# A change to a kernel

A Trainium2 kernel in raw Bass. Each change is traced through the code before it is run; then its result is given, and at the end why.

## The inputs

From the reference program:

~~~python
kernel_name = 'mk_prb_d1_jaxref_r8_b3a478'
_drawn_inputs = setup_inputs
def setup_inputs(seed: int=0):
    np.random.seed(seed)
    _w = jnp.asarray
    def _L0_attn_setup():
        import jax, jax.numpy as jnp
        import numpy as np
        B, N, D_MODEL, H, D_HEAD = (1, 256, 128, 16, 64)
        A0, A1, LIM = (1.0, 1.0, 1.0)
        def _fastmax_causal_p1(q, k, v):
            qn = jnp.max(jnp.linalg.norm(q, axis=-1), axis=-1)[..., None, None]
            kn = jnp.max(jnp.linalg.norm(k, axis=-1), axis=-1)[..., None, None]
            q = LIM * q / qn
            k = LIM * k / kn
            n = q.shape[2]
            kv = jnp.cumsum(k[..., :, None] * v[..., None, :], axis=2)
            num = A0 * jnp.cumsum(v, axis=2) + A1 * jnp.einsum('bhnd,bhnde->bhne', q, kv)
            ksum = jnp.cumsum(k, axis=2)
            den = A0 * jnp.arange(1, n + 1, dtype=q.dtype) + A1 * jnp.einsum('bhnd,bhnd->bhn', q, ksum)
            return num / den[..., None]
        key = jax.random.key(seed)
        ks = jax.random.split(key, 6)
        s = 1.0 / np.sqrt(D_MODEL).astype(np.float32)
        return {'X': jax.random.normal(ks[0], (B, N, D_MODEL), jnp.float32), 'Wq': jax.random.normal(ks[1], (H * D_HEAD, D_MODEL), jnp.float32) * s, 'Wk': jax.random.normal(ks[2], (H * D_HEAD, D_MODEL), jnp.float32) * s, 'Wv': jax.random.normal(ks[3], (H * D_HEAD, D_MODEL), jnp.float32) * s, 'Wo': jax.random.normal(ks[4], (D_MODEL, H * D_HEAD), jnp.float32) * s, 'bo': jnp.zeros((D_MODEL,), jnp.float32)}
    _L0_attn_in = _L0_attn_setup()
    def _L0_ffn_setup():
        import jax, jax.numpy as jnp
        import numpy as np
        NUM_EXPERTS = 8
        TOP_K = 2
        B, T, D, F = (4, 256, 128, 352)
        key = jax.random.key(seed)
        ks = jax.random.split(key, 5)
        return {'x': jax.random.normal(ks[0], (B, T, D), dtype=jnp.float32), 'router_w': jax.random.normal(ks[1], (D, NUM_EXPERTS), dtype=jnp.float32) * 0.02, 'gate_proj': jax.random.normal(ks[2], (NUM_EXPERTS, D, F), dtype=jnp.float32) * 0.02, 'up_proj': jax.random.normal(ks[3], (NUM_EXPERTS, D, F), dtype=jnp.float32) * 0.02, 'down_proj': jax.random.normal(ks[4], (NUM_EXPERTS, F, D), dtype=jnp.float32) * 0.02}
    _L0_ffn_in = _L0_ffn_setup()
    _d = {'L0_attn_X': _L0_attn_in['X'], 'L0_attn_Wq': _L0_attn_in['Wq'], 'L0_attn_Wk': _L0_attn_in['Wk'], 'L0_attn_Wv': _L0_attn_in['Wv'], 'L0_attn_Wo': _L0_attn_in['Wo'], 'L0_attn_bo': _L0_attn_in['bo'], 'L0_ffn_router_w': _L0_ffn_in['router_w'], 'L0_ffn_gate_proj': _L0_ffn_in['gate_proj'], 'L0_ffn_up_proj': _L0_ffn_in['up_proj'], 'L0_ffn_down_proj': _L0_ffn_in['down_proj']}
    _x0 = _d['L0_attn_X']
    _d['L0_attn_X'] = jax.random.normal(jax.random.fold_in(jax.random.key(seed), 1), (8, 1024, 128), dtype=_x0.dtype)
    del _x0
    return _d
def setup_inputs(seed=0):
    import zlib
    import numpy as np
    out = dict(_drawn_inputs(seed))
    spreads = {'L0_attn_bo': (0.0, 0.42)}
    factors = {'L0_ffn_router_w': 8.0,
     'L0_ffn_gate_proj': 8.0,
     'L0_ffn_up_proj': 8.0,
     'L0_ffn_down_proj': 8.0,
     'L0_attn_Wq': 8.0,
     'L0_attn_Wk': 8.0}
    for name, (base, spread) in spreads.items():
        noise = np.random.default_rng([zlib.crc32(name.encode()), seed]).standard_normal(out[name].shape)
        drawn = base * np.exp(spread * noise) if base else spread * noise
        out[name] = jnp.asarray(drawn.astype(out[name].dtype))
    for name, factor in factors.items():
        out[name] = (out[name] * factor).astype(out[name].dtype)
    return out
~~~

## The kernel

This version passes the check below. Parts that the changes do not touch are left out, as marked.

~~~python
import numpy as np
import concourse.bass as bass
from concourse import mybir
from contextlib import ExitStack
B, N, D = 8, 1024, 128
H, DH = 16, 64
E, F = 8, 352
P = 128
C = B * N // P
CB = N // P
HP = H // 2
NCP = CB // 2
SUB = 2 * CB
V1 = DH + 1
K2 = 2
TILES = K2 * C + E
TAIL = 10
CAP = B * N + P
SLOTS = E * CAP + TAIL * P
ROW = D + 4
DST, WGT = D, D + 1
SPARE = E + TAIL
RT = 8
OB = 4
FT = 3
# ... lines 26 to 31 stand in the diff
    i32 = mybir.dt.int32
    ALU, ACT, AX = mybir.AluOpType, mybir.ActivationFunctionType, mybir.AxisListType
    xs_d = nc.dram_tensor("sorted_tokens", (SLOTS, ROW), f32, kind="Internal").ap()
    ys_d = nc.dram_tensor("expert_rows", (K2 * B * N + SPARE * P, D), f32, kind="Internal").ap()
    ctx = ExitStack()
    with ctx:
        at = [nc.sbuf_base]
        def place(name, shape, dt=f32, size=4):
            n = size
            for d in shape[1:]:
                n *= d
            t = nc.alloc_sbuf_tensor_at(name, shape, dt, offset=at[0])
            at[0] += -(-n // 32) * 32
            return t
        at[0] = -(-at[0] // 32) * 32
        xa = place("xa", [P, C, D])
        ident = place("ident", [P, P])
# ... lines 49 to 51 left out
        before, ones = place("before", [P, P], bf16, 2), place("ones", [P, P], bf16, 2)
# ... lines 53 to 61 left out
        iop, dump = place("iop", [P, 1]), place("dump", [P, RT], i32)
# ... lines 63 to 83 left out
        VC = place("VC", [P, 2, HP, V1], bf16, 2)
# ... lines 85 to 89 left out
        xTh, xTl = place("xTh", [P, NCP, 2, P], f32r), place("xTl", [P, NCP, 2, P], f32r)
# ... lines 91 to 112 left out
        assert at[0] <= over_x
        at[0] = over_x
# ... lines 115 to 121 stand in the diff
        aT = place("aT", [P, 2, FT, P])
        yt = place("yt", [P, RT, D])
# ... lines 124 to 129 left out
        blank = place("blank", [P, TAIL, ROW])
# ... lines 131 to 142 left out
        blank2 = place("blank2", [P, E, ROW])
        at[0] = shared
        er = place("er", [P, OB, K2, CB, D])
        ot = place("ot", [P, OB, CB, D])
        end4 = at[0]
        assert max(end_att, end4) <= nc.sbuf_usable_end, (end_att, end4, nc.sbuf_usable_end)
        bank = [ctx.enter_context(nc.psum_tensor(f"bank{n}", [P, 512], f32)) for n in range(NB)]
        sems = {}
# ... lines 151 to 163 stand in the diff
        e_xh, e_xs, e_L, e_f, e_sq, e_mx, e_xsr, e_vcf, e_vc, e_R, e_c, e_rk, e_kn, e_A, e_st, e_rd, e_num, e_v, e_nT, e_y = (
            sem(f"e_{n}") for n in ("xh", "xs", "L", "f", "sq", "mx", "xsr", "vcf", "vc", "R", "c", "rk", "kn", "A", "st",
                                    "rd", "num", "v", "nT", "y"))
        e_n1 = sem("e_n1")
        s_mx, s_croot, s_mm, s_exp, s_rows = sem("s_mx"), sem("s_croot"), sem("s_mm"), sem("s_exp"), sem("s_rows")
        e_q0, e_q, r_slot, r_pad = sem("e_q0"), sem("e_q"), sem("r_slot"), sem("r_pad")
        c_m = [sem("c_m0"), sem("c_m1")]
        c_out = [[sem(f"c_out{k}{s}") for s in range(2)] for k in range(K2)]
        s_blank = sem("s_blank")
# ... lines 173 to 192 stand in the diff
            return slice(DH * n, DH * n + DH)
        def rank_at(b):
            return 3 if b < B - 1 else 1
        def uses_x(G):
            return [("x", G)]
# ... lines 198 to 209 left out
        def uses_D(g):
            return [("D", g, t, hg) for hg in range(2) for t in range(1 if g % CB == CB - 1 else 2)]
# ... lines 212 to 215 left out
        def psum_order():
            for j in range(2):
                yield from uses_x(j)
            for j in range(NCP):
                yield from uses_fills(j, 0)
# ... lines 221 to 227 stand in the diff
                yield from uses_fills(j, 1)
                yield from uses_norm(j, 0)
            yield from uses_V(0)
            yield from uses_norm(3, 1)
            yield from uses_V(1)
# ... lines 233 to 237 left out
            for g in range(C):
                b, c = g // CB, g % CB
                G, more = NCP * (b + 1) + c // 2, b < B - 1
# ... lines 241 to 243 left out
                if c == CB - 1 and more:
# ... lines 245 to 247 left out
                    yield from uses_norm(G, 1)
                    yield ("O", g - 1)
                    yield from uses_T(g)
                    yield ("C", b + 1)
                    yield from uses_D(g + 1)
# ... lines 253 to 270 stand in the diff
                    yield from uses_S(g + 1)
                if c < CB - 2:
                    yield from uses_S(g + 2)
                if c == rank_at(b):
                    yield ("R", b)
                if more:
                    if c > 0:
                        yield from uses_norm(G - 1 + c % 2, 1 - c % 2)
# ... lines 279 to 284 stand in the diff
        AT = {job: n for n, job in enumerate(JOBS)}
        def pbank(*job):
            return bank[AT[job] % NB]
        def st_no(b, c, t, hg):
            return (4 * CB - 2) * b + 4 * c + 2 * t + hg + 1
        FREED = {
# ... lines 291 to 299 left out
            "D": lambda g, t, hg: (e_st, st_no(g // CB, g % CB, t, hg)),
            "N": lambda g, hg, par: (e_num, 4 * g + 2 * hg + par + 1),
# ... lines 302 to 307 stand in the diff
            if n >= 0:
                s, v = FREED[JOBS[n][0]](*JOBS[n][1:])
                pe.wait_ge(s, v)
        block = ctx.enter_context(nc.Block())
        @block.sync
        def _(sp):
            sp.dma_start(xa[:, 0:CB, :], x[0]).then_inc(x_in[0], 16)
            sp.dma_start(wraw[:, 0:H * DH], wkq[:, 0:H * DH]).then_inc(w_in[0], 16)
            sp.dma_start(wraw[:, H * DH:2 * H * DH], wkq[:, H * DH:2 * H * DH]).then_inc(w_in[1], 16)
            sp.dma_start(rwf[:], rw).then_inc(w_in[2], 16)
            sp.dma_start(xa[:, CB:2 * CB, :], x[1]).then_inc(x_in[1], 16)
            sp.dma_start(wvraw[:], wv).then_inc(w_in[3], 16)
            sp.dma_start(WoT[:], wo).then_inc(w_in[4], 16)
            sp.dma_start(bob[:], bo.rearrange("(a d) -> a d", a=1).broadcast_to([P, D])).then_inc(w_in[4], 16)
            for n in range(2, B):
                sp.dma_start(xa[:, n * CB:(n + 1) * CB, :], x[n]).then_inc(x_in[n], 16)
            sp.wait_ge(s_blank, 2)
            sp.dma_start(xs_d[E * CAP:SLOTS, :].rearrange("(t p) d -> p t d", p=P), blank[:]).then_inc(z_tail, 16)
            sp.wait_ge(a_n, 2 * B * NCP)
            sp.dma_start(gu[:], gate_up_w).then_inc(f_w, 16)
            sp.wait_ge(f_dz, 1)
            sp.dma_start(dn[:, 0:2], down_head).then_inc(f_dn, 16)
            sp.dma_start(dn[0:F - 2 * P, 2], down_tail).then_inc(f_dn, 16)
# ... lines 331 to 338 stand in the diff
                row = sp.snap(tile_reg[r % 2], min_val=0, max_val=SLOTS - P)
                sp.dma_start(xt[:, r, :], xs_d[bass.ds(row, P), :]).then_inc(f_xt[r], 16)
            load_tile(0, 0)
# ... lines 342 to 366 stand in the diff
                               base=0, pattern=[[-1, P]], channel_multiplier=1).then_inc(s_const, 1)
            pool.wait_ge(s_wl, 2)
            for t, v in ((blank[:], 0.0), (psel[:], 0.0), (sel[:], 0.0), (tri[:], 1.0), (before[:], 1.0), (ones[:], 1.0),
                         (onesf[:], 1.0), (first[:], 1.0),
                         (xsr[:], 0.0), (pre[:, 0:1], 0.0), (vaug[:, :, :, :, DH:V1], 1.0), (xn[:, :, D:ROW], 0.0)):
# ... lines 372 to 391 left out
            pool.iota(dump[:], pattern=[[P, RT]], base=K2 * B * N, channel_multiplier=1).then_inc(s_late, 1)
# ... lines 393 to 397 left out
            for n in range(6):
                pool.affine_select(out=sel[:], in_=sel[:], compare_op=ALU.not_equal, fill=1.0,
# ... lines 400 to 413 stand in the diff
            def scatter(g, k):
                pool.indirect_dma_start(xs_d, bass.IndirectOffsetOnAxis(ap=slot[:, g % XR, k:k + 1], axis=0),
# ... lines 416 to 422 left out
            for b in range(B):
                pool.wait_ge(r_slot, b + 1)
                if b == 0:
                    pool.wait_ge(z_tail, 16)
                if b == B - 1:
                    pool.wait_ge(a_N, 2 * (b * CB + 1) + 2)
                    pool.memset(blank2[:], 0.0).then_inc(s_blank, 1)
                    pool.wait_ge(s_blank, 3)
                    pool.iota(blank2[:, :, DST], pattern=[[P, E]], base=K2 * B * N, channel_multiplier=1,
                              allow_small_or_imprecise_dtypes=True).then_inc(s_blank, 1)
                    pool.iota(iot[:], pattern=[[1, TILES + 2]], base=0, channel_multiplier=0,
                              allow_small_or_imprecise_dtypes=True).then_inc(s_blank, 1)
                    pool.wait_ge(s_blank, 5)
# ... lines 436 to 442 stand in the diff
                    put_meta(g, 0)
                    scatter(g, 0)
# ... lines 445 to 447 left out
            pool.wait_ge(a_V, 2 * C)
            pool.memset(dn[:, FT - 1], 0.0).then_inc(f_dz, 1)
            for k in range(K2):
# ... lines 451 to 477 stand in the diff
            start_ahead(act, (f_yt, 1), spare=2)
            def batch_root(b):
                act.wait_ge(s_stat, b + 1)
                act.activation(tr[:], tv[:], ACT.Sqrt).then_inc(s_sqrt, 1)
            def normalise(g):
                b = g // CB
                act.wait_ge(s_rs, b + 1)
                if b >= 2:
                    act.wait_ge(c_out[1][g % 2], 16 * ((g - XR) // 2 + 1))
                act.activation(xn[:, g % XR, 0:D], xa[:, g, :], ACT.Identity,
                               scale=rstd[:, g % XR:g % XR + 1], bias=nmr[:, g % XR:g % XR + 1]).then_inc(n_xn, 1)
            def x_hi(G):
                act.wait_ge(a_x, G + 1)
                act.activation(xTh[:, G % NCP].rearrange("p c i -> p (c i)"), pbank("x", G)[:, 0:2 * P], ACT.Copy).then_inc(e_xh, 1)
            def square(G, f):
# ... lines 493 to 496 left out
                src = ks if f < 4 else qs
                act.activation(sq[:, f % 4], src[:, G % NCP, 2 * (f % 4):2 * (f % 4) + 2, :].rearrange("p h i -> p (h i)"),
                               ACT.Square).then_inc(e_sq, 1)
            def keys_out(g):
                act.wait_ge(a_KT, g + 1)
                for par in range(2):
                    act.activation(kn[:, par].rearrange("p h e -> p (h e)"), pbank("KT", g, par)[:], ACT.Copy).then_inc(e_kn, 1)
            def values_out(g):
                for par in range(2):
                    act.wait_ge(a_V, 2 * g + par + 1)
                    act.activation(vaug[:, g % 2, par, :, 0:DH], pbank("V", g, par)[:].rearrange("p (h e) -> p h e", e=DH),
                                   ACT.Copy).then_inc(e_v, 1)
            def heads_out(g):
                for h in range(2):
                    act.wait_ge(a_T, 2 * g + h + 1)
                    act.activation(numT[:, 4 * h:4 * h + 4, :].rearrange("p h i -> p (h i)"), pbank("T", g, h)[:],
                                   ACT.Copy).then_inc(e_nT, 1)
# ... lines 514 to 523 left out
            def weights_hi(n):
                act.wait_ge(w_in[n // 2], 16)
                act.activation(Wh[:, 512 * n:512 * n + 512], wraw[:, 512 * n:512 * n + 512], ACT.Copy).then_inc(s_wh, 1)
# ... lines 527 to 536 left out
            act.activation(rwh[:], rwf[:], ACT.Copy).then_inc(s_wh, 1)
# ... lines 538 to 540 left out
            for n in range(2):
                act.activation(Wvh[:, 512 * n:512 * n + 512], wvraw[:, 512 * n:512 * n + 512], ACT.Copy).then_inc(s_wvh, 1)
            for j in range(NCP):
                for f in range(4):
# ... lines 545 to 554 stand in the diff
            scale_root(0)
            values_out(1)
            keys_out(0)
            scale_q(0, 0)
# ... lines 559 to 564 stand in the diff
                if c > 0:
                    heads_out(g - 1)
                if c == CB - 1 and more:
                    if b < B - 2:
                        normalise(CB * (b + 2))
# ... lines 570 to 576 left out
                    keys_out(g + 2)
# ... lines 578 to 589 stand in the diff
                if g + 2 < C:
# ... lines 591 to 597 left out
                if c in (1, 3, 4) and more:
                    n = c + 1 if c < 4 else c + 2
                    normalise(CB * (b + 1) + n)
                    normalise(CB * (b + 1) + n + 1)
# ... lines 602 to 625 stand in the diff
                    tile_hi(i + 1, 1 - s)
                    act.wait_ge(f_g, ev(1, i))
                    act.wait_ge(f_act, ev(1, i - 2))
                    act.activation(sl[:, s, :], bank[1 + s][:, 0:F], ACT.Silu).then_inc(f_sl, 1)
# ... lines 630 to 644 stand in the diff
                links[0] += 1
                ins.then_inc(s_chain, 1)
                dve.wait_ge(s_chain, links[0])
# ... lines 648 to 653 left out
            def chunk_stats(g):
                if g % CB == 0:
                    dve.wait_ge(x_in[g // CB], 16)
                dve.bn_stats(bns[:, g % CB, :], xa[:, g, :]).then_inc(s_bs, 1)
            def batch_stats(b):
                dve.wait_ge(s_bs, CB * (b + 1))
                for c in range(CB):
                    links[0] += 1
                    dve.bn_aggr(mv[:, c, :], bns[:, c, :]).then_inc(s_chain, 1)
                dve.wait_ge(s_chain, links[0])
                dve.tensor_scalar(tv[:], mv[:, :, 1], EPS, None, ALU.add).then_inc(s_stat, 1)
            def batch_scale(b):
                cs = slice(b % 2 * CB, b % 2 * CB + CB)
                dve.wait_ge(s_sqrt, b + 1)
                rsqrt(rstd[:, cs], tv[:], tr[:], tt[:])
                dve.scalar_tensor_tensor(nmr[:, cs], mv[:, :, 0], -1.0, rstd[:, cs], ALU.mult, ALU.mult).then_inc(s_rs, 1)
            def weights_lo(n):
                o = slice(512 * n, 512 * n + 512)
                dve.wait_ge(s_wh, n + 1)
                dve.tensor_tensor(Wl[:, o], wraw[:, o], Wh[:, o], ALU.subtract).then_inc(s_wl, 1)
            def x_lo(G):
                dve.wait_ge(e_xh, G + 1)
                src = pbank("x", G)
# ... lines 677 to 679 left out
                dve.tensor_reduce(xs[:, 4 * j:4 * j + 4], src[:, 0:2 * P].rearrange("p (s i) -> p s i", i=DH),
                                  AX.X, ALU.add).then_inc(e_xs, 1)
            def copy_fill(G, f):
                dve.wait_ge(a_f, 8 * G + f + 1)
                dst = ks if f < 4 else qs
                dve.tensor_copy(dst[:, G % NCP, 2 * (f % 4):2 * (f % 4) + 2, :].rearrange("p h i -> p (h i)"),
                                pbank("f", G, f)[:]).then_inc(e_f, 1)
            def logits_out(G):
                j = G % NCP
                dve.wait_ge(a_l, G + 1)
                dve.tensor_copy(L[:, G // NCP % 2, 2 * j:2 * j + 2, :].rearrange("p c e -> p (c e)"), pbank("l", G)[:, 0:2 * E]).then_inc(e_L, 1)
# ... lines 691 to 698 left out
            def values_parts(b):
                dve.wait_ge(a_vc, b + 1)
                src = pbank("VC", b)[:].rearrange("p (h e) -> p h e", e=DH)
                part = VC[:, b % 2, :, 0:DH]
                yf, sf = yv[:].rearrange("p h e -> p (h e)"), pbank("VC", b)[:]
                link(dve.tensor_copy(part, src))
                links[0] += 1
                dve.scalar_tensor_tensor(yv[:], part, negf[:, 0:1], src, ALU.mult, ALU.add).then_inc(s_chain, 1)
                dve.wait_ge(s_chain, links[0])
                dve.sem_inc(e_vcf, 1)
                link(dve.tensor_copy(part, yv[:]))
                link(dve.scalar_tensor_tensor(yv[:], part, negf[:, 1:2], yv[:], ALU.mult, ALU.add))
                dve.tensor_copy(part, yv[:]).then_inc(e_vc, 1)
# ... lines 712 to 720 left out
            def scale_out(b):
# ... lines 722 to 724 left out
                dve.tensor_copy(cvec[:], pbank("C", b)[:, 0:HP]).then_inc(e_c, 1)
# ... lines 726 to 728 left out
            def mask(g):
                dve.wait_ge(a_S, g + 1)
                for par in range(2):
                    dve.scalar_tensor_tensor(A[:, g % 2, par], pbank("S", g, par)[:].rearrange("p (h i) -> p h i", i=DH), 1.0,
                                             causal[:].unsqueeze(1).broadcast_to([P, HP, DH]), ALU.add, ALU.mult).then_inc(e_A, 1)
# ... lines 734 to 750 left out
            def state(g):
                b, c = g // CB, g % CB
                for t in range(1 if c == CB - 1 else 2):
                    for hg in range(2):
                        s, hs = 2 * c + t, slice(4 * hg, 4 * hg + 4)
                        dve.wait_ge(a_D, 2 * g + hg + 1)
                        d = pbank("D", g, t, hg)[:, 0:4 * V1]
# ... lines 758 to 765 stand in the diff
                                dve.wait_ge(e_st, st_no(b, c, 0, hg))
                            dve.tensor_tensor(new, d, st[:, s % 4, hs, :].rearrange("p h e -> p (h e)"), ALU.add).then_inc(e_st, 1)
            def attended(g):
                dve.wait_ge(a_O, g + 1)
                dve.tensor_tensor(xa[:, g, :], pbank("O", g)[:, 0:D], xa[:, g, :], ALU.add).then_inc(e_y, 1)
            def add_bias(b):
                if b == 0:
                    dve.wait_ge(w_in[4], 32)
# ... lines 774 to 779 stand in the diff
                link(dve.tensor_tensor(eqw[:], src, best[:].unsqueeze(2).broadcast_to(bc), ALU.is_equal))
# ... lines 781 to 784 left out
            def choose_first(b):
# ... lines 786 to 796 left out
                dve.sem_inc(s_mm, 1)
# ... lines 798 to 805 left out
            def place_rows(b):
                dve.wait_ge(a_r, b + 1)
                cs = slice(b * CB, (b + 1) * CB)
                src = pbank("R", b)
                link(dve.tensor_tensor(t8[:], src[:, 0:E], run[:], ALU.add))
                dve.tensor_tensor(run[:], src[:, E:2 * E], run[:], ALU.add).then_inc(e_rk, 1)
# ... lines 812 to 840 left out
            def rows_of():
# ... lines 842 to 846 left out
                dve.tensor_copy(tile_e[:, 2:TILES + 2], tef[:, 0:TILES]).then_inc(f_te, 1)
# ... lines 848 to 868 left out
            dve.tensor_tensor(rwl[:], rwf[:], rwh[:], ALU.subtract).then_inc(s_wrl, 1)
            weights_lo(2)
            weights_lo(3)
            for j in range(NCP):
                for f in range(4):
                    copy_fill(j, f)
                if j == 0:
                    for n in range(2):
                        o = slice(512 * n, 512 * n + 512)
                        dve.wait_ge(s_wvh, n + 1)
                        dve.tensor_tensor(Wvl[:, o], wvraw[:, o], Wvh[:, o], ALU.subtract).then_inc(s_wvl, 1)
# ... lines 880 to 882 left out
                if j == 1:
                    dve.wait_ge(s_late, 9)
# ... lines 885 to 896 stand in the diff
                    dve.wait_ge(s_const, 15)
# ... lines 898 to 901 left out
                    dve.tensor_scalar(cntf[DH:P, 0:1], cntf[DH:P, 0:1], -float(DH * DH), None, ALU.add).then_inc(s_chain, 1)
                    links[0] += 1
                    dve.tensor_scalar(cntf[:, 1:2], negf[:, 0:1], 1.0, None, ALU.add).then_inc(s_chain, 1)
                    dve.wait_ge(s_chain, links[0])
                    link(dve.tensor_tensor(cntf[:, 0:1], cntf[:, 0:1], cntf[:, 1:2], ALU.mult))
                    for n in range(2):
# ... lines 908 to 920 stand in the diff
                if c == 0 and g > 0:
                    attended(g - 1)
                heads(g)
                if c == CB - 1 and more:
# ... lines 925 to 930 left out
                    scale_out(b + 1)
# ... lines 932 to 939 stand in the diff
                    x_lo(G + 1)
# ... lines 941 to 946 stand in the diff
                    choose_first(b)
# ... lines 948 to 978 left out
                    tiles_of()
# ... lines 980 to 1023 stand in the diff
            start_ahead(pe, (f_aT, 1), spare=1)
            start_ahead(pe, (f_y, 1), spare=2)
# ... lines 1026 to 1029 left out
            def transpose_x(G):
                wait_bank(pe, "x", G)
                pe.wait_ge(n_xn, 2 * G + 2)
                for i in range(2):
                    last = pe.transpose(pbank("x", G)[:, P * i:P * i + P], xn[:, (2 * G + i) % XR, 0:D], ident[:])
                last.then_inc(a_x, 1)
# ... lines 1036 to 1062 left out
            def values(g):
                j, i = g // 2 % NCP, g % 2
                for par in range(2):
# ... lines 1066 to 1069 left out
                    split3(pbank("V", g, par)[:], xTh[:, j, i], xTl[:, j, i], Wvh[:, w], Wvl[:, w]).then_inc(a_V, 1)
# ... lines 1071 to 1079 left out
            def spread(b):
                wait_bank(pe, "C", b)
# ... lines 1082 to 1084 left out
                pe.matmul(pbank("C", b)[:, 0:HP], psel[:], R[:].rearrange("p g l -> p (g l)"), start=True, stop=True).then_inc(a_c, 1)
            def rank(b):
# ... lines 1087 to 1089 left out
                pe.matmul(pbank("R", b)[:, E:2 * E], ones[:], rowsum[:], start=True, stop=True).then_inc(a_r, 1)
# ... lines 1091 to 1116 left out
            def heads_from(g):
# ... lines 1118 to 1120 left out
                for hg in range(2):
                    for par in range(2):
                        wait_bank(pe, "N", g, hg, par)
# ... lines 1124 to 1150 left out
            def outer(g):
                pe.wait_ge(e_kn, 2 * g + 2)
                pe.wait_ge(e_v, 2 * g + 2)
                ts = range(1 if g % CB == CB - 1 else 2)
                for hg in range(2):
                    for t in ts:
                        wait_bank(pe, "D", g, t, hg)
                    for i in range(4):
                        for t in ts:
                            for par in range(2):
                                r = halves(t)
                                last = pe.matmul(pbank("D", g, t, hg)[halves(par), V1 * i:V1 * i + V1], kn[r, par, 4 * hg + i, :],
                                                 vaug[r, g % 2, par, 4 * hg + i, :], start=True, stop=True)
                    last.then_inc(a_D, 1)
# ... lines 1165 to 1184 left out
            for j in range(NCP):
                for f in range(4):
                    fill(j, f)
# ... lines 1188 to 1194 stand in the diff
                for f in range(4, 8):
                    fill(j, f)
# ... lines 1197 to 1205 left out
            for g in range(C):
                b, c = g // CB, g % CB
                G, more = NCP * (b + 1) + c // 2, b < B - 1
# ... lines 1209 to 1211 left out
                if c == CB - 1 and more:
# ... lines 1213 to 1219 left out
                    spread(b + 1)
                    outer(g + 1)
# ... lines 1222 to 1239 stand in the diff
                    scores(g + 1)
                if c < CB - 2:
# ... lines 1242 to 1244 left out
                if more:
                    if c > 0:
                        norms(G - 1 + c % 2, 1 - c % 2)
                    for f in range(4):
# ... lines 1249 to 1254 stand in the diff
            expert_reg = [pe.alloc_register(f"expert{n}") for n in range(4)]
            def load_expert(i, r):
                pe.reg_load(expert_reg[r % 4], tile_e[0:1, bass.ds(i + 2, 1)])
            def tile_expert(r):
                return pe.snap(expert_reg[r % 4], min_val=0, max_val=E - 1)
            def transpose_tile(i, r):
                pe.wait_ge(f_xTl, ev(1, i - 1))
                pe.transpose(bank[0][:, 0:P], xt[:, r, 0:D], ident[:]).then_inc(f_xT, 1)
            def gate_up(i, s, ex, g, free, done):
                pe.wait_ge(free, ev(1, i - 2))
                wh = guh[:, bass.ds(ex, 1), g, :].rearrange("p a f -> p (a f)")
                wl = gul[:, bass.ds(ex, 1), g, :].rearrange("p a f -> p (a f)")
                split3(bank[1 + 2 * g + s][:, 0:F], xtTh[:, s, :], xtTl[:, s, :], wh, wl).then_inc(done, 1)
            def transpose_hidden(i, s):
                pe.wait_ge(f_act, ev(1, i))
                pe.wait_ge(f_aTc, ev(1, i - 1))
                for t in range(FT):
                    last = pe.transpose(bank[5][:, P * t:P * t + P], act_[:, s, P * t:P * t + P], ident[:])
                last.then_inc(f_aT, 1)
            def down_(i, s, ex):
                pe.wait_ge(f_aTc, ev(1, i))
                pe.wait_ge(f_yt, ev(1, i - 2))
                for t in range(FT):
# ... lines 1278 to 1285 stand in the diff
                load_expert(n, n)
            pe.wait_ge(f_wl, E)
            pe.wait_ge(f_dn, 32)
            with pe.Fori(0, TILES // RT) as i4:
                ex2, ex1 = tile_expert(-2), tile_expert(-1)
                for r in range(RT):
                    i, s = i4 * RT + r, r % 2
                    ex = tile_expert(r)
                    pe.wait_ge(f_xTl, ev(1, i))
                    gate_up(i, s, ex, 0, f_sl, f_g)
                    pe.wait_ge(f_xt[(r + 1) % RT], 16 * (i4 + 1) if r < RT - 1 else 16 * (i4 + 2))
                    transpose_tile(i + 1, (r + 1) % RT)
                    transpose_hidden(i - 1, 1 - s)
                    gate_up(i, s, ex, 1, f_act, f_u)
                    load_expert(i + 1, r + 1)
                    down_(i - 2, s, ex2)
                    ex2, ex1 = ex1, ex
# ... lines 1303 to 1309 stand in the diff
    down = a("ffn_down_proj")
    return {
        "x": a("attn_X").reshape(B, CB, P, D).transpose(0, 2, 1, 3),
        "wkq": np.concatenate([a("attn_Wk").T, a("attn_Wq").T], axis=1),
        "wv": a("attn_Wv").reshape(HP, 2, DH, D).transpose(3, 1, 0, 2).reshape(D, H * DH),
# ... lines 1315 to 1335 left out
~~~

## The check

Each version is built for the chip and then run in the instruction-level simulator with its race detector on. The run must end, and the outputs must be finite and agree with the reference within bounds. A version can fail by a data race, a semaphore race, a deadlock, NaN or inf, wrong values, a read of memory that it has not written, or a refusal by the build. The simulator fills memory that was never written with NaN and refuses most reads of bytes that still belong to an earlier tile. The race detector takes semaphore waits and drains, with what follows from them, as order. Queue order serves between TensorE's matmuls and transposes, except in the row-tile case below; on another engine it does not order a compute instruction's write after an earlier compute instruction's read, whatever the distance. It also counts as data races, when nothing orders them, two engines on one PSUM bank and 32-partition quadrant, reads included; two matmuls from different row tiles of one tiling mode into one bank and quadrant; and two Pool instructions in which different Q7 cores both read or both write the same 16 partitions, the cores being counted from each operand's start partition. A wait on an engine's compute instruction covers its earlier compute instructions. Most reads of SBUF or PSUM bytes last written under another tensor's name are refused, padding included.

## Change 1, to the kernel above

~~~diff
--- before.py
+++ after.py
@@ -26,6 +26,7 @@
 AHEAD = 8
 XR = 2 * CB
 NB = 8
+PIECES = [(b, 0, CB) for b in range(B - 1)] + [(B - 1, 0, CB // 2), (B - 1, CB // 2, CB)]
 EPS = 1e-5
 def build(nc, x, wkq, wv, wo, bo, rw, gate_up_w, down_head, down_tail, out):
     f32, f32r, bf16 = mybir.dt.float32, mybir.dt.float32r, mybir.dt.bfloat16
@@ -115,7 +116,6 @@
         dn = place("dn", [P, FT, E, D])
         xt = place("xt", [P, RT, ROW])
         xtTh, xtTl = place("xtTh", [P, 2, P], f32r), place("xtTl", [P, 2, P], f32r)
-        wd = place("wd", [P, RT, 2])
         wdi = place("wdi", [P, RT], i32)
         sl = place("sl", [P, 2, F])
         act_ = place("act_", [P, 2, FT * P])
@@ -151,13 +151,12 @@
         def sem(name):
             sems[name] = ctx.enter_context(nc.semaphore(name))
             return sems[name]
-        phase = sem("phase")
         s_pass = sem("s_pass")
         x_in, w_in = [sem(f"x_in{n}") for n in range(B)], [sem(f"w_in{n}") for n in range(5)]
         s_pool, s_const, s_late = sem("s_pool"), sem("s_const"), sem("s_late")
         s_chain, s_bs, s_stat, s_sqrt, s_rs = sem("s_chain"), sem("s_bs"), sem("s_stat"), sem("s_sqrt"), sem("s_rs")
         s_wh, s_wl, s_wrl, s_wvh, s_wvl = sem("s_wh"), sem("s_wl"), sem("s_wrl"), sem("s_wvh"), sem("s_wvl")
-        z_tail, z_out = sem("z_tail"), sem("z_out")
+        z_tail = sem("z_tail")
         n_xn = sem("n_xn")
         a_x, a_l, a_f, a_n, a_vc, a_c, a_r, a_KT, a_S, a_D, a_I, a_N, a_V, a_T, a_O = (
             sem(f"a_{n}") for n in ("x", "l", "f", "n", "vc", "c", "r", "KT", "S", "D", "I", "N", "V", "T", "O"))
@@ -173,20 +172,17 @@
         f_w, f_wh, f_wl = sem("f_w"), sem("f_wh"), sem("f_wl")
         f_dn, f_dz = sem("f_dn"), sem("f_dz")
         f_xt, f_sc = [sem(f"f_xt{n}") for n in range(RT)], [sem(f"f_sc{n}") for n in range(RT)]
-        f_xT, f_xTh, f_xTl, f_wd, f_wi, f_g, f_u, f_sl, f_act, f_aT, f_aTc, f_y, f_yt = (
+        f_xT, f_xTh, f_xTl, f_wd, f_g, f_u, f_sl, f_act, f_aT, f_aTc, f_y, f_yt = (
             sem(f"f_{n}") for n in
-            ("xT", "xTh", "xTl", "wd", "wi", "g", "u", "sl", "act", "aT", "aTc", "y", "yt"))
+            ("xT", "xTh", "xTl", "wd", "g", "u", "sl", "act", "aT", "aTc", "y", "yt"))
         o_in, o_out = [sem(f"o_in{n}") for n in range(OB)], [sem(f"o_out{n}") for n in range(OB)]
-        o_a, o_b = sem("o_a"), sem("o_b")
+        o_b = sem("o_b")
         f_ms, f_te = sem("f_ms"), sem("f_te")
         def ev(n, c, k=0):
             return n * (c + AHEAD) + k + 1
         def start_ahead(eng, *pairs, spare=0):
             for s, n in pairs:
                 eng.sem_inc(s, n * AHEAD - spare)
-        def barrier(eng, n):
-            eng.drain().then_inc(phase, 1)
-            eng.wait_ge(phase, 5 * n)
         def landed(r):
             return 1 if r < RT - 2 else 2
         def halves(n):
@@ -221,7 +217,7 @@
                 yield from uses_logits(j)
                 if j < 2:
                     yield from uses_x(j + 2)
-                if j == 2:
+                if j == 3:
                     yield ("VC", 0)
                 if j > 0:
                     yield from uses_norm(j - 1, 1)
@@ -253,18 +249,16 @@
                     yield from uses_KT(g + 2)
                     yield from uses_S(g + 1)
                     continue
-                if g + 1 < C:
-                    yield from uses_D(g + 1)
-                if c in (0, 2, 4) and more:
-                    yield from uses_x(G)
                 if g + 2 < C:
                     yield from uses_V(g + 2)
-                if c == 5 and more:
-                    yield from uses_x(G + 1)
+                if c in (0, 2, 4, 5) and more:
+                    yield from uses_x(G + (c == 5))
                 if c == 6 and more:
                     yield ("VC", b + 1)
                 if c > 0:
                     yield ("O", g - 1)
+                if g + 1 < C:
+                    yield from uses_D(g + 1)
                 if g + 2 < C:
                     yield from uses_KT(g + 2)
                 if c == 0:
@@ -279,6 +273,8 @@
                     yield from uses_fills(G, c % 2)
                     if c % 2 == 0:
                         yield from uses_logits(G)
+                if g == C - 1:
+                    yield ("tile",)
                 yield from uses_T(g)
             yield ("O", C - 1)
         JOBS = list(psum_order())
@@ -302,6 +298,7 @@
             "V": lambda g, par: (e_v, 2 * g + par + 1),
             "T": lambda g, h: (e_nT, 2 * g + h + 1),
             "O": lambda g: (e_y, g + 1),
+            "tile": lambda: (f_xTl, ev(1, 0)),
         }
         def wait_bank(pe, *job):
             n = AT[job] - NB
@@ -331,8 +328,10 @@
             for k in range(K2):
                 for s in range(2):
                     sp.wait_ge(c_out[k][s], 16 * (C // 2))
-            sp.wait_ge(z_out, 16 * E)
+            for r in range(RT):
+                sp.wait_ge(f_sc[r], 16 * landed(r))
             sp.wait_ge(f_te, 1)
+            sp.wait_ge(f_ms, 3)
             tile_reg = [sp.alloc_register(f"row{n}") for n in range(2)]
             def load_tile(i, r):
                 sp.reg_load(tile_reg[r % 2], tile_r[0:1, bass.ds(i, 1)])
@@ -342,25 +341,22 @@
             with sp.Fori(0, TILES // RT) as i4:
                 for r in range(RT):
                     i = i4 * RT + r
-                    sp.wait_ge(f_xT, ev(1, i - 3))
-                    sp.wait_ge(f_wd, ev(1, i - 3))
+                    sp.wait_ge(f_yt, ev(1, i - RT + 1))
+                    sp.wait_ge(f_wd, ev(1, i - RT + 1))
                     sp.sem_inc(s_pass, 1)
                     load_tile(i + 1, (r + 1) % RT)
-            barrier(sp, 1)
-            with sp.Fori(0, B // OB) as b4:
-                for s in range(OB):
-                    b = b4 * OB + s
-                    sp.wait_ge(o_b, ev(1, b - OB))
-                    for k in range(K2):
-                        sp.dma_start(er[:, s, k], ys_d[bass.ds((b + B * k) * N, N), :].rearrange("(p c) d -> p c d", p=P)
-                                     ).then_inc(o_in[s], 16)
+            for r in range(RT):
+                sp.wait_ge(f_sc[r], 16 * (TILES // RT + landed(r)))
+            for n, (b, lo, hi) in enumerate(PIECES):
+                if b >= OB:
+                    sp.wait_ge(o_b, b - OB + 1)
+                for k in range(K2):
+                    rows = ys_d[(b + B * k) * N:(b + B * k + 1) * N, :].rearrange("(p c) d -> p c d", p=P)
+                    sp.dma_start(er[:, b % OB, k, lo:hi], rows[:, lo:hi, :]).then_inc(o_in[b % OB], 16)
             for s in range(OB):
-                sp.wait_ge(o_out[s], 16 * (B // OB + 1))
+                sp.wait_ge(o_out[s], 16 * sum(b % OB == s for b, lo, hi in PIECES))
         @block.gpsimd
         def _(pool):
-            start_ahead(pool, (o_a, 1), (f_wi, 1))
-            for t in o_out:
-                pool.sem_inc(t, 16)
             pool.memset(ident[:], 0.0).then_inc(s_pool, 1)
             pool.wait_ge(s_pool, 1)
             pool.affine_select(out=ident[:], in_=ident[:], compare_op=ALU.not_equal, fill=1.0,
@@ -400,14 +396,6 @@
                                    base=-(DH * (n // 3) + SUB * (n % 3)), pattern=[[-1, SUB], [0, DH]],
                                    channel_multiplier=1).then_inc(s_late, 1)
                 pool.wait_ge(s_late, 14 + n)
-            for r in range(RT):
-                for n in range(landed(r)):
-                    if n > 0:
-                        pool.wait_ge(f_sc[r], 16)
-                    pool.indirect_dma_start(ys_d, bass.IndirectOffsetOnAxis(ap=dump[0:16, r:r + 1], axis=0),
-                                            blank[0:16, 0, 0:D], None).then_inc(f_sc[r], 16)
-            for r in range(RT):
-                pool.wait_ge(f_sc[r], 16 * landed(r))
             def put_meta(g, k):
                 pool.tensor_copy(xn[:, g % XR, D:D + 2], meta[:, g, k, :]).then_inc(c_m[k], 1)
                 pool.wait_ge(c_m[k], g + 1)
@@ -436,7 +424,11 @@
                     pool.wait_ge(r_pad, 1)
                     for e in range(E):
                         pool.indirect_dma_start(xs_d, bass.IndirectOffsetOnAxis(ap=pad[:, e:e + 1], axis=0),
-                                                blank2[:, e, :], None).then_inc(z_out, 16)
+                                                blank2[:, e, :], None).then_inc(f_sc[e], 16)
+                    for r in range(RT - 2, RT):
+                        pool.wait_ge(f_sc[r], 16)
+                        pool.indirect_dma_start(ys_d, bass.IndirectOffsetOnAxis(ap=dump[0:16, r:r + 1], axis=0),
+                                                blank2[0:16, r, 0:D], None).then_inc(f_sc[r], 16)
                 for c in range(CB):
                     g = b * CB + c
                     pool.wait_ge(a_N, 2 * (b * CB + (4 + c if b < B - 1 else 2 + c // 2)) + 1)
@@ -451,27 +443,19 @@
                 for s in range(2):
                     pool.wait_ge(c_out[k][s], 16 * (C // 2))
             pool.memset(act_[:], 0.0).then_inc(f_ms, 1)
-            pool.memset(wd[:], 0.0).then_inc(f_ms, 1)
+            pool.memset(xt[:, RT - 2:RT, D:ROW], 0.0).then_inc(f_ms, 1)
             pool.memset(aT[:], 0.0).then_inc(f_ms, 1)
             with pool.Fori(0, TILES // RT) as i4:
                 for r in range(RT):
                     i = i4 * RT + r
                     pool.wait_ge(f_sc[r], 16 * (i4 + landed(r)))
                     pool.wait_ge(f_wd, ev(1, i))
-                    pool.sem_inc(s_pass, 1)
-                    pool.tensor_copy(wdi[:, r:r + 1], wd[:, r, 0:1]).then_inc(f_wi, 1)
-                    pool.wait_ge(f_wi, ev(1, i))
                     pool.wait_ge(f_yt, ev(1, i))
                     pool.sem_inc(s_pass, 1)
                     pool.indirect_dma_start(ys_d, bass.IndirectOffsetOnAxis(ap=wdi[:, r:r + 1], axis=0),
                                             yt[:, r, :], None).then_inc(f_sc[r], 16)
             for r in range(RT):
                 pool.wait_ge(f_sc[r], 16 * (TILES // RT + landed(r)))
-            barrier(pool, 1)
-            with pool.Fori(0, B // OB) as b4:
-                for s in range(OB):
-                    pool.wait_ge(o_in[s], 16 * K2 * (b4 + 1))
-                    pool.tensor_tensor(er[:, s, 0], er[:, s, 0], er[:, s, 1], ALU.add).then_inc(o_a, 1)
         @block.scalar
         def _(act):
             start_ahead(act, (f_xTh, 1), (f_sl, 1))
@@ -545,10 +529,6 @@
                     square(j, f)
                 if j < 2:
                     x_hi(j + 2)
-                if j == 2:
-                    batch_root(1)
-                    normalise(CB)
-                    normalise(CB + 1)
                 for f in range(4, 8):
                     square(j, f)
             values_out(0)
@@ -559,6 +539,9 @@
             scale_q(0, 1)
             keys_out(1)
             scale_q(0, 2)
+            batch_root(1)
+            normalise(CB)
+            normalise(CB + 1)
             for g in range(C):
                 b, c = g // CB, g % CB
                 G, more = NCP * (b + 1) + c // 2, b < B - 1
@@ -578,12 +561,10 @@
                     scale_q(b + 1, 1)
                     scale_q(b + 1, 2)
                     continue
-                if c in (0, 2, 4) and more:
-                    x_hi(G)
                 if g + 2 < C:
                     values_out(g + 2)
-                if c == 5 and more:
-                    x_hi(G + 1)
+                if c in (0, 2, 4, 5) and more:
+                    x_hi(G + (c == 5))
                 if c == rank_at(b):
                     act.wait_ge(s_mm, b + 1)
                     act.activation(mm[:], mm[:], ACT.Exp).then_inc(s_exp, 1)
@@ -602,24 +583,24 @@
                 if more:
                     for f in range(4):
                         square(G, 4 * (c % 2) + f)
-                if b == B - 1 and c >= 6:
-                    if c == 6:
+                if b == B - 1 and c in (5, 6):
+                    if c == 5:
                         act.wait_ge(f_w, 16)
                         act.wait_ge(a_N, 2 * (g - 1) + 2)
                         act.wait_ge(f_te, 1)
-                    for e in range(4 * (c - 6), 4 * (c - 6) + 4):
+                    for e in range(4 * (c - 5), 4 * (c - 5) + 4):
                         act.activation(guh[:, e], gu[:, e], ACT.Copy).then_inc(f_wh, 1)
+            def tile_hi(i, s, src=bank[0]):
+                act.wait_ge(f_xT, ev(1, i))
+                act.wait_ge(f_u, ev(1, i - 2))
+                act.activation(xtTh[:, s, :], src[:, 0:P], ACT.Copy).then_inc(f_xTh, 1)
+            tile_hi(0, 0, pbank("tile"))
             heads_out(C - 1)
             act.preload_act_table(ACT.Silu)
-            def tile_hi(i, s):
-                act.wait_ge(f_xT, ev(1, i))
-                act.wait_ge(f_u, ev(1, i - 2))
-                act.activation(xtTh[:, s, :], bank[0][:, 0:P], ACT.Copy).then_inc(f_xTh, 1)
             def result(i, r, s, uses):
                 act.wait_ge(f_y, ev(1, i))
                 act.wait_ge(f_sc[r], 16 * uses)
-                act.activation(yt[:, r, :], bank[6 + s][:, 0:D], ACT.Copy, scale=wd[:, r, 1:2]).then_inc(f_yt, 1)
-            tile_hi(0, 0)
+                act.activation(yt[:, r, :], bank[6 + s][:, 0:D], ACT.Copy, scale=xt[:, r, WGT:WGT + 1]).then_inc(f_yt, 1)
             with act.Fori(0, TILES // RT) as i4:
                 for r in range(RT):
                     i, s = i4 * RT + r, r % 2
@@ -630,15 +611,12 @@
                     result(i - 2, (r - 2) % RT, s, i4 + 1)
             result(TILES - 2, RT - 2, 0, TILES // RT + 1)
             result(TILES - 1, RT - 1, 1, TILES // RT + 1)
-            barrier(act, 1)
-            with act.Fori(0, B // OB) as b4:
-                for s in range(OB):
-                    b = b4 * OB + s
-                    act.wait_ge(o_b, ev(1, b))
-                    act.dma_start(out[bass.ds(b, 1)].rearrange("a p c d -> p (a c) d"), ot[:, s]).then_inc(o_out[s], 16)
+            for n, (b, lo, hi) in enumerate(PIECES):
+                act.wait_ge(o_b, n + 1)
+                act.dma_start(out[b, :, lo:hi], ot[:, b % OB, lo:hi]).then_inc(o_out[b % OB], 16)
         @block.vector
         def _(dve):
-            start_ahead(dve, (f_xTl, 1), (f_wd, 1), (f_act, 1), (o_b, 1))
+            start_ahead(dve, (f_xTl, 1), (f_wd, 1), (f_act, 1))
             start_ahead(dve, (f_aTc, 1), spare=1)
             links = [0]
             def link(ins):
@@ -758,8 +736,6 @@
                         new = st[:, (s + 1) % 4, hs, :].rearrange("p h e -> p (h e)")
                         if s == 0:
                             dve.wait_ge(z_tail, 16)
-                            for r in range(RT):
-                                dve.wait_ge(f_sc[r], 16 * landed(r))
                             dve.tensor_copy(new, d).then_inc(e_st, 1)
                         else:
                             if t == 1:
@@ -774,6 +750,12 @@
                 dve.wait_ge(n_xn, CB * (b + 1))
                 xb = xa[:, b * CB:(b + 1) * CB, :]
                 link(dve.tensor_tensor(xb, xb, bob[:].unsqueeze(1).broadcast_to([P, CB, D]), ALU.add))
+            def tile_lo(i, s, src=bank[0]):
+                dve.wait_ge(f_xTh, ev(1, i))
+                dve.tensor_tensor(xtTl[:, s, :], src[:, 0:P], xtTh[:, s, :], ALU.subtract).then_inc(f_xTl, 1)
+            def tile_meta(i, r, uses):
+                dve.wait_ge(f_sc[r], 16 * (uses + landed(r)))
+                dve.tensor_copy(wdi[:, r:r + 1], xt[:, r, DST:DST + 1]).then_inc(f_wd, 1)
             bc = [P, CB, E]
             full = [P, TILES + 2, E]
             def first_of(best, src, k):
@@ -885,12 +867,10 @@
                     values_before(0)
                 if j > 0:
                     norm_max(j - 1, 1)
-                if j == 1:
-                    for c in range(CB, 2 * CB):
-                        chunk_stats(c)
-                    batch_stats(1)
                 for f in range(4, 8):
                     copy_fill(j, f)
+                if j == 3:
+                    values_parts(0)
                 norm_max(j, 0)
                 if j == 2:
                     dve.wait_ge(s_late, 9)
@@ -908,13 +888,15 @@
                         links[0] += 1
                         dve.tensor_copy(VC[:, n, :, DH], cntf[:, 0:1].broadcast_to([P, HP])).then_inc(s_chain, 1)
                     dve.wait_ge(s_chain, links[0])
-                    values_parts(0)
-                    batch_scale(1)
             norm_max(3, 1)
             scale_of(0)
             scale_out(0)
             mask(0)
             state(0)
+            for c in range(CB, 2 * CB):
+                chunk_stats(c)
+            batch_stats(1)
+            batch_scale(1)
             for g in range(C):
                 b, c = g // CB, g % CB
                 G, more = NCP * (b + 1) + c // 2, b < B - 1
@@ -932,8 +914,6 @@
                     state(g + 1)
                     mask(g + 1)
                     continue
-                if g + 1 < C:
-                    state(g + 1)
                 if c in (0, 2, 4) and more:
                     x_lo(G)
                 if c == 5 and more:
@@ -941,6 +921,8 @@
                     values_before(b + 1)
                 if c > 0:
                     attended(g - 1)
+                if g + 1 < C:
+                    state(g + 1)
                 if c == 6 and more:
                     values_parts(b + 1)
                 if c == 0 and not more:
@@ -980,44 +962,42 @@
                 if b == B - 1 and c == 4:
                     rows_of()
                 if b == B - 1 and c == 6:
-                    dve.wait_ge(z_out, 16 * E)
+                    for r in range(RT):
+                        dve.wait_ge(f_sc[r], 16 * landed(r))
+                if g == C - 1:
+                    tile_lo(0, 0, pbank("tile"))
+                    tile_meta(0, 0, 0)
                 if b == B - 1 and c >= 6:
-                    for e in range(4 * (c - 6), 4 * (c - 6) + 4):
+                    for e in range(6 * (c - 6), 6 if c == 6 else E):
                         dve.wait_ge(f_wh, e + 1)
                         dve.tensor_tensor(gul[:, e], gu[:, e], guh[:, e], ALU.subtract).then_inc(f_wl, 1)
             attended(C - 1)
-            def tile_lo(i, s):
-                dve.wait_ge(f_xTh, ev(1, i))
-                dve.tensor_tensor(xtTl[:, s, :], bank[0][:, 0:P], xtTh[:, s, :], ALU.subtract).then_inc(f_xTl, 1)
-            def tile_meta(i, r):
-                dve.wait_ge(f_wi, ev(1, i - RT))
-                dve.wait_ge(f_yt, ev(1, i - RT))
-                dve.tensor_copy(wd[:, r, :], xt[:, r, D:D + 2]).then_inc(f_wd, 1)
             def hidden_out(i, s):
                 dve.wait_ge(f_aT, ev(1, i))
                 dve.wait_ge(f_y, ev(1, i - 2))
                 dve.tensor_copy(aT[:, s].rearrange("p t i -> p (t i)"), bank[5][:, 0:FT * P]).then_inc(f_aTc, 1)
             dve.wait_ge(f_ms, 3)
-            tile_lo(0, 0)
-            tile_meta(0, 0)
             with dve.Fori(0, TILES // RT) as i4:
                 for r in range(RT):
                     i, s = i4 * RT + r, r % 2
                     tile_lo(i + 1, 1 - s)
-                    tile_meta(i + 1, (r + 1) % RT)
+                    tile_meta(i + 1, (r + 1) % RT, i4 if r < RT - 1 else i4 + 1)
                     hidden_out(i - 1, 1 - s)
                     dve.wait_ge(f_sl, ev(1, i))
                     dve.wait_ge(f_u, ev(1, i))
                     dve.wait_ge(f_aT, ev(1, i - 2))
                     dve.tensor_tensor(act_[:, s, 0:F], bank[3 + s][:, 0:F], sl[:, s, :], ALU.mult).then_inc(f_act, 1)
             hidden_out(TILES - 1, 1)
-            barrier(dve, 1)
-            with dve.Fori(0, B // OB) as b4:
-                for s in range(OB):
-                    b = b4 * OB + s
-                    dve.wait_ge(o_out[s], 16 * (b4 + 1))
-                    dve.wait_ge(o_a, ev(1, b))
-                    dve.tensor_tensor(ot[:, s], er[:, s, 0], xa[:, bass.ds(b * CB, CB), :], ALU.add).then_inc(o_b, 1)
+            seen = [0] * OB
+            for b, lo, hi in PIECES:
+                s = b % OB
+                seen[s] += 1
+                dve.wait_ge(o_in[s], 16 * K2 * seen[s])
+                if b >= OB and lo == 0:
+                    dve.wait_ge(o_out[s], 16)
+                o_ = ot[:, s, lo:hi]
+                link(dve.tensor_tensor(o_, er[:, s, 0, lo:hi], xa[:, b * CB + lo:b * CB + hi, :], ALU.add))
+                dve.tensor_tensor(o_, o_, er[:, s, 1, lo:hi], ALU.add).then_inc(o_b, 1)
         @block.tensor
         def _(pe):
             start_ahead(pe, (f_xT, 1), (f_g, 1), (f_u, 1))
@@ -1188,7 +1168,7 @@
                 logits(j)
                 if j < 2:
                     transpose_x(j + 2)
-                if j == 2:
+                if j == 3:
                     sums(0)
                 if j > 0:
                     norms(j - 1, 1)
@@ -1222,18 +1202,16 @@
                     keys(g + 2)
                     scores(g + 1)
                     continue
-                if g + 1 < C:
-                    outer(g + 1)
-                if c in (0, 2, 4) and more:
-                    transpose_x(G)
                 if g + 2 < C:
                     values(g + 2)
-                if c == 5 and more:
-                    transpose_x(G + 1)
+                if c in (0, 2, 4, 5) and more:
+                    transpose_x(G + (c == 5))
                 if c == 6 and more:
                     sums(b + 1)
                 if c > 0:
                     project(g - 1)
+                if g + 1 < C:
+                    outer(g + 1)
                 if g + 2 < C:
                     keys(g + 2)
                 if c == 0:
@@ -1249,6 +1227,10 @@
                         fill(G, 4 * (c % 2) + f)
                     if c % 2 == 0:
                         logits(G)
+                if g == C - 1:
+                    wait_bank(pe, "tile")
+                    pe.wait_ge(f_xt[0], 16)
+                    pe.transpose(pbank("tile")[:, 0:P], xt[:, 0, 0:D], ident[:]).then_inc(f_xT, 1)
                 turn(g)
             project(C - 1)
             pe.wait_ge(e_y, C)
@@ -1278,8 +1260,6 @@
                     last = pe.matmul(bank[6 + s][:, 0:D], aT[:, s, t, :], dn[:, t, bass.ds(ex, 1), :].rearrange("p a f -> p (a f)"),
                                      start=(t == 0), stop=(t == FT - 1))
                 last.then_inc(f_y, 1)
-            pe.wait_ge(f_xt[0], 16)
-            transpose_tile(0, 0)
             pe.wait_ge(f_ms, 3)
             pe.wait_ge(f_te, 1)
             for n in (-2, -1, 0):
@@ -1303,7 +1283,6 @@
             transpose_hidden(TILES - 1, 1)
             for n in (TILES - 2, TILES - 1):
                 down_(n, n % 2, tile_expert(n))
-            barrier(pe, 1)
 def laid_out(inputs):
     def a(name):
         return np.asarray(inputs["L0_" + name])
~~~

### Trace

1. The hunks in order.
- Constants: adds `PIECES`, 9 entries; batch 7 is split into (7,0,4) and (7,4,8).
- Layout: `wd` goes, 64 bytes per partition; later buffers move down.
- Semaphores: `phase`, `z_out`, `f_wi`, `o_a` and `barrier` go.
- PSUM order: `VC` moves from j=2 to j=3, `D` after `O`, the x uses are merged; a `("tile",)` job is added, freed by `f_xTl`.
- SP: new waits on `f_sc`, `f_ms`, `f_yt`; the final loop walks `PIECES`.
- Pool: pads count on `f_sc[e]`; dump rows come from `blank2`; a memset of `xt[:, 6:8, D:ROW]` replaces that of `wd`; the final add leaves Pool.
- ACT: batch 1 normalising moves later, `guh` earlier, tile 0 is taken inside the attention; scale comes from `xt`.
- DVE: batch 1 statistics move, `tile_meta` writes `wdi`, the output sums walk `PIECES`.
- PE: matching order; tile 0 is transposed at g = C-1.

2. Counts on `f_sc`. `landed(r)` is 1 for r<6 and 2 for r=6,7. The pads add 16 to each of `f_sc[0..7]`. For r=6,7 Pool waits `f_sc[r]` at 16 and scatters `blank2[0:16, r, 0:D]`, giving 32. The two increments are separated by that wait, so 16 can only mean the pad DMA. `blank2` has E=8 blocks, its memset was awaited at `s_blank` 3, and the iota writes only column DST. The totals match `landed`.

3. Does `blank` lose a guard? `state` at s=0 drops its wait on `f_sc` but keeps `z_tail`. The dump scatters no longer read `blank`; its one printed DMA is the tail fill, which counts on `z_tail`. Closed by `dve.wait_ge(z_tail, 16)`.

4. Is an `xt` slot reloaded too early? At step i SP loads tile i+1 over tile i-7 and waits `f_yt` and `f_wd` at `ev(1, i-7)` = i+2. `f_yt` starts at 6; `result(-2)` makes 7, `result(0)` makes 9 = `ev(1,0)`. At i=5 the load into slot 6 waits for 7, so the dummy `result(-2)` has read `xt[:, 6, WGT]`. At i=6 it waits for 8. At i=135 it waits for 137, tile 128's result. `f_wd` starts at 8 and `tile_meta(0)` makes 9, so tile i-7's metadata has also been read.

5. Who writes the weights that the dummy results read? Pool's memset of `xt[:, 6:8, D:ROW]` is the second `f_ms` increment. ACT has no direct wait in `result`, but `f_y` at `ev(1,-2)` = 7 needs `down_(-2)`, which PE issues after `pe.wait_ge(f_ms, 3)`. For real tiles the chain is `f_xt`, `f_xT`, then ACT's own `tile_hi`. SP waits `f_ms` at 3 before its first load, so the memset does not meet a DMA.

6. `tile_meta` reads `xt` with no `f_xt` wait. The preceding `tile_lo` of the same tile waits `f_xTh`, which follows `f_xT`, which follows PE's `f_xt`. Its write of `wdi` waits `f_sc`: for r=0..6, `i4 + landed`; for r=7, slot 0, `i4+1 + landed`, that is, tile i-7's scatter has landed. That scatter needs a result made at ACT step i-5, so no cycle forms. The fp32 to int32 values stay below 18,688, well under the 2^24 within which VectorE is exact.

7. `yt` reuse. `result` waits `16 * uses`, with uses = i4+1. Tile 8 in slot 0 runs at i=10, i4=1, and needs 32, pad plus tile 0. Tile 14 in slot 6 runs at i4=2 and needs 48, two initial plus tile 6. These hold.

8. The early tile 0. PE's transpose comes just before `turn(C-1)`, as in the job list, and waits for `f_xt[0]`. SP reaches that load after `c_out`, `f_sc`, `f_te` and `f_ms`; those rest on heads up to g=61 and values up to C-1, all earlier on PE. ACT's `tile_hi(0)` precedes `heads_out(C-1)`; DVE's `tile_lo(0)` follows `heads(C-1)`. The loop's first write of bank 0 waits `f_xTl` at 9, which is this subtraction. No deadlock. Which attention buffers lie under `xtTh` and `wdi` is in left-out layout lines.

9. Order changes. PE `project` then `outer`, DVE `attended` then `state`, and the job list `O` then `D` agree. `VC` at j=3 is drained by `values_parts(0)` before `norm_max(3,0)`; PE needs none of DVE's later work for it. Batch 1: DVE's `batch_stats(1)` follows `state(0)`, and ACT's `batch_root(1)` follows `keys_out(1)`, which `state(0)` does not need. DVE's six `gul` copies at c=6 need `f_wh` 6, which ACT reaches at the end of its c=6. What `guh` overlies at c=5 is in left-out lines.

10. The barrier's removal. SP waits every `f_sc[r]` at `16 * (17 + landed(r))`. Those scatters follow all results, hence all `down_`, `hidden_out`, and the extra tile 136 work that each engine issued earlier. So the `er` loads start after the expert phase, and `ys_d` is complete.

11. The output pieces, semaphore by semaphore. SP runs `sp.wait_ge(o_b, b - OB + 1)`, then two DMAs per piece, each `.then_inc(o_in[b % OB], 16)`. For b=3, `o_in[3]` goes 0 to 32. For (7,0,4) SP waits `o_b` at 4, so b=3 was consumed, and issues two DMAs. For (7,4,8) the wait is again `o_b` at 4, already met, so two more DMAs go out on the same `o_in[3]` at once. Four DMAs, worth 64, are then in flight on it.

12. What does DVE wait for? `seen[3]` is 2 for the first half, so it waits `o_in[3]` at 64, then 96 for the second. From 32, the first 32 of 64 increments satisfy it. Can the second half's increments supply some? The Trainium skill, on DMA, says that a transfer's engines finish independently, each posting +1, and that two in-flight DMAs sharing one semaphore can pass the first's threshold before it has landed. Being on one queue does not order these DMAs' increments. So the wait at 64 can be met by a mix of both pieces, and DVE may read `er[:, 3, k, 0:4]` before it lands.

13. Does another wait order them? DVE's only other wait there is `o_out[3]` at 16, about b=3's output. Nothing stands between the pieces on SP. `o_out[3]` itself is sound: batch 7's outputs start after DVE's writes, and SP finally waits for 48. For b=4..6 each `o_in` has only one piece in flight past 32, awaited in full. The fault is confined to `o_in[3]`.

14. Weighing. Slot recycling, the early tile and the removed barrier close on printed waits. The `o_in[3]` wait at 64 is open on every schedule: four unordered DMAs feed it, and two of them belong to the later piece. The forecast is a semaphore race there; the unprotected `er` read is its consequence. The unseen layout is the lesser risk.

Verdict before the run: it fails with a semaphore race (chance of passing: 7 in 100).

### Result

The version failed with a semaphore race.

~~~text
SemaphoreRace: DVE (I-7975) waits for semaphore $217 o_in3 >= 64, which can be met by SP (I-377) (incremented it to 48), SP (I-378) (incremented it to 64) and also by SP (I-380) (incremented it to 80), SP (I-381) (incremented it to 96): on hardware the wait may pass after either.
~~~

## Trying a fix

Steps 11 and 12 found this fault. SP I-377 and I-378 are the (7, 0, 4) loads, I-380 and I-381 those of (7, 4, 8). DVE I-7975 waits `o_in3` at 64 for the first pair only. A separate semaphore keeps both halves in flight.

~~~diff
--- before.py
+++ after.py
@@ -176,5 +176,5 @@
             sem(f"f_{n}") for n in
             ("xT", "xTh", "xTl", "wd", "g", "u", "sl", "act", "aT", "aTc", "y", "yt"))
-        o_in, o_out = [sem(f"o_in{n}") for n in range(OB)], [sem(f"o_out{n}") for n in range(OB)]
+        o_in, o_out = [sem(f"o_in{n}") for n in range(OB + 1)], [sem(f"o_out{n}") for n in range(OB)]
         o_b = sem("o_b")
         f_ms, f_te = sem("f_ms"), sem("f_te")
@@ -353,5 +353,5 @@
                 for k in range(K2):
                     rows = ys_d[(b + B * k) * N:(b + B * k + 1) * N, :].rearrange("(p c) d -> p c d", p=P)
-                    sp.dma_start(er[:, b % OB, k, lo:hi], rows[:, lo:hi, :]).then_inc(o_in[b % OB], 16)
+                    sp.dma_start(er[:, b % OB, k, lo:hi], rows[:, lo:hi, :]).then_inc(o_in[b % OB + (lo > 0)], 16)
             for s in range(OB):
                 sp.wait_ge(o_out[s], 16 * sum(b % OB == s for b, lo, hi in PIECES))
@@ -989,9 +989,10 @@
                     dve.tensor_tensor(act_[:, s, 0:F], bank[3 + s][:, 0:F], sl[:, s, :], ALU.mult).then_inc(f_act, 1)
             hidden_out(TILES - 1, 1)
-            seen = [0] * OB
+            seen = [0] * (OB + 1)
             for b, lo, hi in PIECES:
                 s = b % OB
-                seen[s] += 1
-                dve.wait_ge(o_in[s], 16 * K2 * seen[s])
+                q = s + (lo > 0)
+                seen[q] += 1
+                dve.wait_ge(o_in[q], 16 * K2 * seen[q])
                 if b >= OB and lo == 0:
                     dve.wait_ge(o_out[s], 16)
~~~

Only (7, 4, 8) has `lo > 0`, so its two loads count on `o_in[4]`, awaited at 32. `o_in[3]` then ends at 64, and its last two loads start after `o_b` 4, hence after the wait at 32. `o_out[3]` needs no change, since batch 7's stores follow DVE's wait at 16. One semaphore is added, a small risk against the limit. A layout overlap or a later fault hidden by this one is the larger risk. Chance of passing: 88 in 100.

The patched version passed the check.

The run confirms that a separate count for (7, 4, 8) closes the race, and that the added semaphore fits the build. It is a cure: DVE's wait at 64 now counts only batch 3 and (7, 0, 4), all four of batch 7's loads may still be in flight together, and no part of the change is given up. The patched version was not run on a chip.

## Why change 1 failed

The deciding rule comes from the Trainium skill's page "DMA: Bandwidth & Descriptors": when two DMAs in flight share one semaphore, a wait for the first one's count can pass before it has landed, because the later one's increments can fill the count; the page's advice is one semaphore per in-flight slot, not one per stream.

In the passing kernel Pool awaited each slot's two loads in full, and SP's `o_b` wait held back the next load into that slot.

The race is open on a chip too: DVE could add stale `er[:, 3, k, 0:4]`. That outcome was not run on a chip.

The trace in hindsight. Steps 11 and 12 decided it, and step 13 rightly confined it to `o_in[3]`.

Steps 8 and 9 left the overlay of `xtTh`, `wdi` and `guh` open because layout lines are left out. The patched version leaves those parts as they were and passes, so the checker found no fault in them. That settles nothing about the chip. The trace named no second fault, and the run showed none.

To carry over. When several DMAs count on one semaphore, as the pieces of a split load may, check whether each later DMA's increments are ordered after the wait for the earlier count, or after the increments that this wait counts. If they are ordered after neither, the wait can be met by the later DMA's increments. A wait between the pieces that only repeats a count the engine had already waited for before the first piece, as the second `o_b` wait at 4 does here, gives no such order.
